# A change to a kernel

A Trainium2 kernel in Tile for eight cores. Each change is traced through the code before it is run; then its result is given, and at the end why.

## The reference

~~~python
import numpy as np
import jax
import jax.numpy as jnp
def _softmax(x, axis=-1):
    return jax.nn.softmax(x, axis=axis)
def _gelu(x):
    return jax.nn.gelu(x, approximate=True)
def _silu(x):
    return jax.nn.silu(x)
def _sigmoid(x):
    return jax.nn.sigmoid(x)
def _layernorm(x, axis=-1, eps=1e-05):
    m = jnp.mean(x, axis=axis, keepdims=True)
    v = jnp.var(x, axis=axis, keepdims=True)
    return (x - m) / jnp.sqrt(v + eps)
def _scatter_add(tgt, idx, src, axis=0):
    return tgt.at[idx].add(src)
def _segment_sum(src, seg, n):
    return jax.ops.segment_sum(src, seg, n)
kernel_name = 'mk_flamingo_gated_d1_seqx_r4_69a3da'
def setup_float32(seed: int=0):
    np.random.seed(seed)
    _w = jnp.asarray
    def _rec_inputs():
        import jax
        import jax.numpy as jnp
        _rk = jax.random.key(0)
        x = -0.000125 + 0.9999 * jax.random.normal(jax.random.fold_in(_rk, 1), (8, 256, 1024), jnp.float32)
        _lenS = 256 - jax.random.randint(jax.random.fold_in(_rk, 7), (8,), 0, max(1, 256 // 4) + 1, jnp.int32)
        _lenS2 = 256 - jax.random.randint(jax.random.fold_in(_rk, 8), (8,), 0, max(1, 256 // 4) + 1, jnp.int32)
        _ctx_4096P = jax.random.normal(jax.random.fold_in(_rk, 11), (8, 16, 1024), jnp.float32)
        _ctx_4096c = jax.random.dirichlet(jax.random.fold_in(_rk, 511), 0.3 * jnp.ones((16,), jnp.float32), (8, 256))
        _ctx_4096t = jnp.einsum('bsk,bkd->bsd', _ctx_4096c, _ctx_4096P)
        _ctx_4096t = _ctx_4096t * jax.lax.rsqrt(jnp.mean(jnp.square(_ctx_4096t)) + 1e-12) * 0.953939
        ctx_4096 = -1.52775e-05 + 0.999936 * (_ctx_4096t + 0.3 * jax.random.normal(jax.random.fold_in(_rk, 611), (8, 256, 1024), jnp.float32))
        _g = jax.random.normal(jax.random.fold_in(_rk, 9001), (2, 1), jnp.float32)
        _g = jnp.sign(_g) * jnp.maximum(jnp.abs(_g), 1.0) + (_g == 0) * 1.0
        g_xattn = _g[0]
        g_ffn = _g[1]
        return (x, ctx_4096, g_xattn, g_ffn)
    x, ctx_4096, g_xattn, g_ffn = _rec_inputs()
    def _L0_xattn_setup():
        import jax, jax.numpy as jnp
        import numpy as np
        B, C, D = (8, 256, 1024)
        GROUPS = 8
        ATTN_SCALE = 1.0
        RESID = 1.0
        EPS = 1e-05
        key = jax.random.key(0)
        ks = jax.random.split(key, 9)
        s = 1.0 / np.sqrt(C)
        return {'inp_q': jax.random.normal(ks[0], (B, C, D), jnp.float32), 'inp_k': jax.random.normal(ks[1], (B, C, D), jnp.float32), 'inp_v': jax.random.normal(ks[2], (B, C, D), jnp.float32), 'Wt': jax.random.normal(ks[3], (C, C), jnp.float32) * s, 'Wp': jax.random.normal(ks[4], (C, C), jnp.float32) * s, 'Wg': jax.random.normal(ks[5], (C, C), jnp.float32) * s, 'Wz': jax.random.normal(ks[6], (C, C // GROUPS), jnp.float32) * s, 'gn_w': jax.random.normal(ks[7], (C,), jnp.float32), 'gn_b': jax.random.normal(ks[8], (C,), jnp.float32)}
    _L0_xattn_all = _L0_xattn_setup()
    _L0_xattn_in = {k: v for k, v in _L0_xattn_all.items() if k in ('Wt', 'Wp', 'Wg', 'Wz', 'gn_w', 'gn_b')}
    del _L0_xattn_all
    def _L0_ffn_setup():
        import jax, jax.numpy as jnp
        import numpy as np
        IN_F = 1024
        OUT_F = 1024
        RANK = 8
        NUM_EXPERTS = 64
        TOP_K = 16
        ROUTER_DIM = 16
        ALPHA = 32
        SCALING = ALPHA / TOP_K
        BOTTLENECK = NUM_EXPERTS * RANK
        key = jax.random.key(0)
        ks = jax.random.split(key, 5)
        x = jax.random.normal(ks[0], (4, 1024, IN_F), dtype=jnp.float32)
        bound_a = float(np.sqrt(6.0 / IN_F))
        A_w = jax.random.uniform(ks[1], (BOTTLENECK, IN_F), jnp.float32, -bound_a, bound_a)
        B_w = jax.random.normal(ks[2], (OUT_F, BOTTLENECK), dtype=jnp.float32) * 0.02
        Wq_w = jax.random.normal(ks[3], (ROUTER_DIM, IN_F), dtype=jnp.float32) * 0.02
        keys = jax.random.normal(ks[4], (NUM_EXPERTS, ROUTER_DIM), dtype=jnp.float32) * 0.01
        return {'x': x, 'A_w': A_w, 'B_w': B_w, 'Wq_w': Wq_w, 'keys': keys}
    _L0_ffn_all = _L0_ffn_setup()
    _L0_ffn_in = {k: v for k, v in _L0_ffn_all.items() if k in ('A_w', 'B_w', 'Wq_w', 'keys')}
    del _L0_ffn_all
    return {'x': x, 'ctx_4096': ctx_4096, 'g_xattn': g_xattn, 'g_ffn': g_ffn, 'L0_xattn_Wt': _L0_xattn_in['Wt'], 'L0_xattn_Wp': _L0_xattn_in['Wp'], 'L0_xattn_Wg': _L0_xattn_in['Wg'], 'L0_xattn_Wz': _L0_xattn_in['Wz'], 'L0_xattn_gn_w': _L0_xattn_in['gn_w'], 'L0_xattn_gn_b': _L0_xattn_in['gn_b'], 'L0_ffn_A_w': _L0_ffn_in['A_w'], 'L0_ffn_B_w': _L0_ffn_in['B_w'], 'L0_ffn_Wq_w': _L0_ffn_in['Wq_w'], 'L0_ffn_keys': _L0_ffn_in['keys']}
def reference_float32(x, ctx_4096, g_xattn, g_ffn, L0_xattn_Wt, L0_xattn_Wp, L0_xattn_Wg, L0_xattn_Wz, L0_xattn_gn_w, L0_xattn_gn_b, L0_ffn_A_w, L0_ffn_B_w, L0_ffn_Wq_w, L0_ffn_keys):
    import jax
    import jax.numpy as jnp
    def _L0_xattn_ref(inp_q, inp_k, inp_v, Wt, Wp, Wg, Wz, gn_w, gn_b):
        import jax, jax.numpy as jnp
        import numpy as np
        B, C, D = (8, 256, 1024)
        GROUPS = 8
        ATTN_SCALE = 1.0
        RESID = 1.0
        EPS = 1e-05
        residual = inp_v * RESID
        t = jnp.einsum('oc,bcd->bod', Wt, inp_v)
        p = jnp.einsum('oc,bcd->bod', Wp, inp_q)
        g = jnp.einsum('oc,bcd->bod', Wg, inp_k)
        b, c, d = t.shape
        cg = c // GROUPS
        tg = t.reshape(b, GROUPS, cg * d)
        pg = p.reshape(b, GROUPS, cg * d)
        gg = g.reshape(b, GROUPS, cg * d)
        att = jnp.sum(pg * gg, axis=-1, keepdims=True) * ATTN_SCALE
        x = (att * tg).reshape(b, c, d)
        xg = x.reshape(b, GROUPS, cg, d)
        Wzg = Wz.reshape(GROUPS, cg, cg)
        y = jnp.einsum('goi,bgid->bgod', Wzg, xg).reshape(b, c, d)
        yg = y.reshape(b, GROUPS, cg * d)
        mu = jnp.mean(yg, axis=-1, keepdims=True)
        var = jnp.var(yg, axis=-1, keepdims=True)
        yn = ((yg - mu) * jax.lax.rsqrt(var + EPS)).reshape(b, c, d)
        return yn * gn_w[None, :, None] + gn_b[None, :, None] + residual
    def _L0_ffn_ref(x, A_w, B_w, Wq_w, keys):
        import jax, jax.numpy as jnp
        import numpy as np
        IN_F = 1024
        OUT_F = 1024
        RANK = 8
        NUM_EXPERTS = 64
        TOP_K = 16
        ROUTER_DIM = 16
        ALPHA = 32
        SCALING = ALPHA / TOP_K
        BOTTLENECK = NUM_EXPERTS * RANK
        q = jnp.einsum('bsd,rd->bsr', x, Wq_w)
        scores = jnp.einsum('bsr,er->bse', q, keys)
        top_vals, top_idx = jax.lax.top_k(scores, TOP_K)
        top_w = jax.nn.softmax(top_vals, axis=-1)
        gate = jnp.sum(jax.nn.one_hot(top_idx, NUM_EXPERTS, dtype=top_w.dtype) * top_w[..., None], axis=-2)
        z = jnp.einsum('bsd,nd->bsn', x, A_w)
        z = z.reshape(*z.shape[:-1], NUM_EXPERTS, RANK)
        z_gated = (z * gate[..., None]).reshape(*z.shape[:-2], BOTTLENECK)
        out = jnp.einsum('bsn,on->bso', z_gated, B_w) * SCALING
        return out
    x = x + jnp.tanh(g_xattn[0]) * _L0_xattn_ref(_layernorm(x, axis=-1), ctx_4096, ctx_4096, L0_xattn_Wt, L0_xattn_Wp, L0_xattn_Wg, L0_xattn_Wz, L0_xattn_gn_w, L0_xattn_gn_b)
    x = x + jnp.tanh(g_ffn[0]) * _L0_ffn_ref(_layernorm(x, axis=-1), L0_ffn_A_w, L0_ffn_B_w, L0_ffn_Wq_w, L0_ffn_keys)
    return x
_drawn_inputs = setup_float32
def setup_float32(seed=0):
    import zlib
    import numpy as np
    out = dict(_drawn_inputs(seed))
    spreads = {}
    factors = {}
    for name, (base, spread) in spreads.items():
        noise = np.random.default_rng([zlib.crc32(name.encode()), seed]).standard_normal(out[name].shape)
        drawn = base * np.exp(spread * noise) if base else spread * noise
        out[name] = jnp.asarray(drawn.astype(out[name].dtype))
    for name, factor in factors.items():
        out[name] = (out[name] * factor).astype(out[name].dtype)
    return out
def setup_inputs():
    return {k: jnp.asarray(v).astype(jnp.bfloat16) for k, v in setup_float32(0).items()}
def reference(**inputs):
    out = reference_float32(**{k: v.astype(jnp.float32) for k, v in inputs.items()})
    return jax.tree.map(lambda v: v.astype(jnp.bfloat16), out)
~~~

## The kernel

This version passes the check below.

~~~python
import concourse.bass as bass
from concourse import mybir
from concourse.libnrt import PhysicalAddress, get_dma_mask_from_physical, logical_to_physical_core_id
FP32 = mybir.dt.float32
BF16 = mybir.dt.bfloat16
ACT = mybir.ActivationFunctionType
ALU = mybir.AluOpType
ET = mybir.EngineType
P = 128
C, D, N, E, R = 256, 1024, 512, 64, 8
H = 512
AX = ("core_a", "core_b", "hbm")
ORDER = """
fill.4 cTp00 cTp01 cT00e cTp10 cT01e cTp11 cT10e xTp00 cT11e tgop xTp01 wzbg xT00e tgc01 S bn00 xT01e wzt M00
bn01 wzte tgc11 xTp10 xTp11 Sse xT10e wc ag0 bn11 wpp xve0 wce wgp bn10 M10 rx0 xT11e M01 SSg wgTe ag1 xve1
M11 tgc00 mh0 rx1 wpTe summ gates2 u00 gates hmg suma ml0 mh1 u01 sumb usq00 ml1 sumd T1h0 hc00 usq01 kt sumc
T1l0 kte tgc10 aS at0 gu0 qk aSe gvb0 ga0 u10 gwum gvc0 qke umg0 tfop saa0 bc2 u11 rch sac0 hc10 usq10 rs0
sab0 bS usq11 T1h1 sb0 bma0 T1l1 hc01 bSe su00 gu1 at1 gvb1 su01 ga1 x100 gvc1 rwb0 sab1 fill.1 xq000 saa1
var00 x101 res00 xq001 sac1 hc11 xq00e0 rs1 xq011 xq00e1 xq010 var01 xq01e1 umg1 xq01e0 sp00 sb1 bma1 bc3 tfg
sp01 vs0 su10 z000 mx0 r20 mr0 z010 sm0 my0 rt0 x110 ex0 z001 su11 ms0 ge0 xq10 rc0 z011 f0 xq10e zg00 var10
x111 sp10 zq00 zg01 xq11 zq00e var11 zq01 o0000 zq01e o0010 rwb1 xq11e o0011 vs1 o0001 y001 sp11 r21 o010 y000
mx1 mr1 o011 g0 rt1 my1 sm1 ms1 z100 y01 ex1 z101 ge1 z110 g1 rc1 f1 z111 zg10 zg11 zq10 zq10e zq11 o100 zq11e
o101 o110 y10 o111 g2 y11 g3
""".split()
ON_ACT = set("""
aSe cT00e cT01e cT10e mh0 mh1 qke su00 su01 su10 su11 wce wgTe xT00e xT01e xT10e xT11e xq00e0 xq10e xq11e
zq00e
""".split())
ON_POOL = set("""
gvc1 hc01 rt0 sac1 sb0 sb1 sumc sumd tfg tgc01 tgc10 tgc11 umg1 vs1 xve0
""".split())
MAPS=[]
def _names(nc):
    return {i.name:0 for i in type(nc).all_instructions(nc)}
def input_shard_spec():
    return {
        "x": (AX, None, None),
        "ctx_4096": (AX, None, None),
        "L0_ffn_A_w": (AX, None),
        "L0_ffn_B_w": (AX, None),
    }
def kernel(tc, ins, outs):
    nc = tc.nc
    out = outs[0]
    x_d = ins["x"][0]
    c_d = ins["ctx_4096"][0]
    v, s, g, te = nc.vector, nc.scalar, nc.gpsimd, nc.tensor
    HS = [slice(0, H), slice(H, D)]
    with tc.sbuf_pool(name="cst", bufs=1) as cp, tc.psum_pool(name="pa", bufs=7) as pa, tc.psum_pool(
        name="pw", bufs=1
    ) as pw:
        def ps(name, dt=FP32):
            return pa.tile([P, 512 if dt == FP32 else 1024], dt, name=name, tag="a")
        def sb(name, shape, dt=FP32):
            return cp.tile(shape, dt, name=name)
        def flat(t):
            return t.rearrange("p a b -> p (a b)")
        x_s = sb("x_s", [P, 2, D], BF16)
        c_s = sb("c_s", [P, 2, D], BF16)
        wt_n = sb("wt_n", [P, 2, C], BF16)
        wz_n = sb("wz_n", [P, 2, 32], BF16)
        wp_n = sb("wp_n", [P, 2, C], BF16)
        wg_n = sb("wg_n", [P, 2, C + 2], BF16)
        a_n = sb("a_n", [64, D], BF16)
        b_n = sb("b_n", [P, N], BF16)
        gnwb = sb("gnwb", [P, 2, 2], BF16)
        gts = sb("gts", [P, 2], BF16)
        keys_n = sb("keys_n", [E, 16], BF16)
        a_m = sb("a_m", [P, 576], BF16)
        a_r = sb("a_r", [P, 8, 576], BF16)
        wq_n = sb("wq_n", [16, P], BF16)
        b_m = sb("b_m", [P, 4, P], BF16)
        b_r = sb("b_r", [P, 8, 4, P], BF16)
        recv = sb("recv", [P, 8, 2, D], BF16)
        wu = sb("wu", [P, H], BF16)
        ident = sb("ident", [P, P], BF16)
        identf = sb("identf", [P, P])
        grp = sb("grp", [P, P])
        dum = sb("dum", [P, 2])
        mhalf = sb("mhalf", [P, 2])
        xT = sb("xT", [P, 8, C], BF16)
        cT = sb("cT", [P, 8, C + 2], BF16)
        with tc.collective(replica_groups=[list(range(8))], shared_outs=[a_r[:], b_r[:], recv[:]], sems=18) as cc, tc.manual_schedule():
            dma = nc.sync.dma_start
            def load(dst, nm):
                w = ins["L0_xattn_" + nm][:].rearrange("(t p) c -> p t c", p=P)
                dma(out=dst[:, :, 0 : w.shape[2]], in_=w)
            def rows_(dst, src, t, cols=slice(0, D)):
                dma(out=dst[:, t, cols], in_=src[t * P : (t + 1) * P, cols])
            for t in range(2):
                for h in range(2):
                    rows_(c_s, c_d, t, HS[h])
            rows_(x_s, x_d, 0, HS[0])
            rows_(x_s, x_d, 0, HS[1])
            load(wz_n, "Wz")
            load(wt_n, "Wt")
            rows_(x_s, x_d, 1, HS[0])
            rows_(x_s, x_d, 1, HS[1])
            load(wp_n, "Wp")
            load(wg_n, "Wg")
            dma(out=a_n[:], in_=ins["L0_ffn_A_w"][:])
            dma(out=b_n[:], in_=ins["L0_ffn_B_w"][:])
            with nc.allow_non_contiguous_dma(reason="tiny"):
                dma(out=keys_n[:], in_=ins["L0_ffn_keys"][:])
                dma(out=gnwb[:, 0, :], in_=ins["L0_xattn_gn_w"][:].rearrange("(t p) -> p t", p=P))
                dma(out=gnwb[:, 1, :], in_=ins["L0_xattn_gn_b"][:].rearrange("(t p) -> p t", p=P))
                dma(out=gts[:, 1:2], in_=ins["g_ffn"][:].partition_broadcast(P))
            v.memset(wu[:], 0.0)
            v.memset(dum[:], 0.0)
            s.activation(out=dum[:], in_=dum[:], func=ACT.Exp)
            g.memset(identf[:], 0.0)
            g.affine_select(out=identf[:], in_=identf[:], compare_op=ALU.not_equal, fill=1.0, base=0,
                            pattern=[[-1, P]], channel_multiplier=1)
            g.tensor_copy(out=ident[:], in_=identf[:])
            with nc.allow_non_contiguous_dma(reason="tiny"):
                g.dma_start(out=gts[:, 0:1], in_=ins["g_xattn"][:].partition_broadcast(P))
                pid = g.partition_id()
                g.dma_start(out=wq_n[:], in_=ins["L0_ffn_Wq_w"][:, bass.ds(pid * P, P)])
            v.memset(mhalf[:], -0.5)
            v.memset(grp[:], 0.0)
            for i in range(4):
                v.memset(grp[32 * i : 32 * i + 32, 32 * i : 32 * i + 32], 1.0 / 32.0)
            v.memset(cT[:, :, C : C + 2], 0.25)
            tiles = {}
            ops = {}
            def op(f):
                ops[f.__name__] = f
                return f
            def ev(name, dst, src):
                (s.copy if name in ON_ACT else v.tensor_copy)(out=dst, in_=src)
            def rpow(dst, src):
                g.tensor_tensor(out=dst, in0=src, in1=mhalf[:, 0 : dst.shape[1]], op=ALU.pow)
            def new(name, dt=FP32):
                tiles[name] = ps(name, dt)
                return tiles[name]
            def transp(name, n, src, rows=P, width=P):
                pt = new(name, BF16)
                for j in range(n):
                    te.transpose(pt[:, j * width : j * width + width], src(j), ident[0:width, 0:width])
                return pt
            def oct(pt):
                return pt[:].rearrange("p (a b) -> p a b", a=8)
            warm_t = pw.tile([P, H], FP32, name="warm_t", tag="w")
            def fill(n):
                for i in range(n):
                    te.matmul(warm_t[:], lhsT=wu[:, 0:P], rhs=wu[:], start=True, stop=True)
            def small(name, shape, dt=FP32):
                if name not in tiles:
                    tiles[name] = sb(name, shape, dt)
                return tiles[name]
            x1 = sb("x1", [P, 2, D], BF16)
            wzb = sb("wzb", [P, 2, P], BF16)
            wzT = sb("wzT", [P, 2, P], BF16)
            wcT_ = sb("wcT_", [P, 2, C], BF16)
            wpT_ = sb("wpT_", [P, 2, C], BF16)
            keysT = sb("keysT", [16, E], BF16)
            @op
            def wzbg():
                e = g if "wzbg" in ON_POOL else v
                for ot in range(2):
                    e.tensor_tensor(out=wzb[:, ot, :].rearrange("p (a b) -> p a b", a=4),
                                    in0=grp[:].rearrange("p (a b) -> p a b", a=4),
                                    in1=wz_n[:, ot, :].unsqueeze(1).to_broadcast([P, 4, 32]), op=ALU.mult)
            @op
            def wzt():
                transp("wzt", 2, lambda j: wzb[:, j, :])
            @op
            def wzte():
                s.activation(out=flat(wzT[:]), in_=tiles["wzt"][:, 0:256], func=ACT.Copy, scale=32.0)
            @op
            def wc():
                pt = new("wc")
                for ct in range(2):
                    for ot in range(2):
                        te.matmul(pt[:, ct * C + ot * P : ct * C + ot * P + P],
                                  lhsT=wt_n[:, ot, ct * P : ct * P + P], rhs=wzT[:, ot, :], start=True, stop=True)
            @op
            def wce():
                ev("wce", flat(wcT_[:]), tiles["wc"][:])
            @op
            def wpp():
                transp("wpp", 4, lambda j: wp_n[:, j % 2, (j // 2) * P : (j // 2) * P + P])
            @op
            def wpTe():
                ev("wpTe", flat(wpT_[:]), tiles["wpp"][:, 0:512])
            @op
            def aS():
                pt = new("aS", BF16)
                for j in range(8):
                    te.transpose(pt[:, j * 64 : j * 64 + 64], a_n[:, j * P : j * P + P], ident[0:64, 0:64])
            @op
            def aSe():
                ev("aSe", a_m[:, 0:512], tiles["aS"][:, 0:512])
            @op
            def kt():
                pt = new("kt", BF16)
                te.transpose(pt[0:16, 0:E], keys_n[:], ident[0:E, 0:E])
            @op
            def kte():
                src = tiles["kt"][0:16, 0:E]
                if "kte" in ON_ACT:
                    s.activation(out=keysT[:], in_=src, func=ACT.Copy, scale=32.0)
                else:
                    v.tensor_scalar(out=keysT[:], in0=src, scalar1=32.0, scalar2=None, op0=ALU.mult)
            @op
            def qk():
                pt = new("qk")
                te.matmul(pt[:, 0:E], lhsT=wq_n[:], rhs=keysT[:], start=True, stop=True)
            @op
            def qke():
                ev("qke", a_m[:, 512:576], tiles["qk"][:, 0:E])
            @op
            def bc2():
                cc.remote_dma_broadcast_einops(a_r[:], a_m[:], remote_sem=cc.sems[-2], repeat="R p f -> S p R f")
                cc.wait_inc(cc.sems[-2], 16, acquire=[a_r[:]])
            @op
            def bS():
                transp("bS", 4, lambda j: b_n[:, j * P : j * P + P])
            @op
            def bSe():
                ev("bSe", flat(b_m[:]), tiles["bS"][:, 0:512])
            @op
            def bc3():
                cc.remote_dma_broadcast_einops(b_r[:].rearrange("p r a b -> p r (a b)"), flat(b_m[:]),
                                               remote_sem=cc.sems[-1], repeat="R p f -> S p R f")
                cc.wait_inc(cc.sems[-1], 16, acquire=[b_r[:]])
            def wcT(ct, t):
                return wcT_[:, ct, t * P : t * P + P]
            def wpT(ct, t):
                return wpT_[:, ct, t * P : t * P + P]
            wgT = sb("wgT", [P, 2, C], BF16)
            @op
            def wgp():
                transp("wgp", 4, lambda j: wg_n[:, j % 2, (j // 2) * P : (j // 2) * P + P])
            @op
            def wgTe():
                ev("wgTe", flat(wgT[:]), tiles["wgp"][:, 0:512])
            tg = sb("tg", [P, 2])
            tf = sb("tf", [P, 1])
            xbn = sb("xbn", [P, 2, 12])
            xmv = sb("xmv", [P, 2, 2])
            xve = sb("xve", [P, 2])
            rx = sb("rx", [P, 2])
            SS = sb("SS", [P, 2, 2], BF16)
            Ss = sb("Ss", [P, 2])
            hm = sb("hm", [P, 2])
            hn = sb("hn", [P, 2])
            @op
            def tgop():
                s.activation(out=tg[:, 0:1], in_=gts[:, 0:1], func=ACT.Tanh)
            @op
            def tfop():
                s.activation(out=tg[:, 1:2], in_=gts[:, 1:2], func=ACT.Tanh)
            @op
            def tfg():
                e = g if "tfg" in ON_POOL else v
                e.tensor_scalar(out=tf[:], in0=tg[:, 1:2], scalar1=64.0, scalar2=None, op0=ALU.mult)
            @op
            def S():
                pt = new("S")
                for t in range(2):
                    for dt in range(8):
                        te.matmul(pt[:, t : t + 1], lhsT=cT[:, dt, t * P : t * P + P], rhs=cT[:, dt, C : C + 1],
                                  start=(dt == 0), stop=(dt == 7))
            @op
            def Sse():
                v.tensor_copy(out=Ss[:], in_=tiles["S"][:, 0:2])
            @op
            def SSg():
                g.tensor_copy(out=SS[:, :, 0], in_=Ss[:])
                g.tensor_tensor(out=SS[:, :, 1], in0=Ss[:], in1=SS[:, :, 0], op=ALU.subtract)
            @op
            def hmg():
                g.tensor_scalar(out=hm[:], in0=Ss[:], scalar1=tg[:, 0:1], scalar2=4.0 / D, op0=ALU.mult, op1=ALU.mult)
                g.tensor_tensor(out=hm[:], in0=hm[:], in1=xmv[:, :, 0], op=ALU.add)
                g.tensor_scalar(out=hn[:], in0=hm[:], scalar1=-1.0, scalar2=None, op0=ALU.mult)
            mh = sb("mh", [P, 2, C + 2], BF16)
            ml = sb("ml", [P, 2, C + 2], BF16)
            hc = sb("hc", [P, 2, D], BF16)
            ujk = sb("ujk", [P, H], BF16)
            ust = sb("ust", [P, 2, 4])
            nb = sb("nb", [P, 2])
            Gs = sb("Gs", [P, 4, 2])
            G1 = sb("G1", [P, 4])
            Gn = sb("Gn", [P, 2])
            @op
            def summ():
                pt = new("G")
                for k in range(2):
                    for t in range(2):
                        for ct in range(2):
                            te.matmul(pt[:, 4 * k + 2 * t : 4 * k + 2 * t + 2],
                                      lhsT=wcT(ct, t) if k else wgT[:, ct, t * P : t * P + P],
                                      rhs=SS[:, ct, :], start=(ct == 0), stop=(ct == 1))
            @op
            def suma():
                v.tensor_copy(out=flat(Gs[:]), in_=tiles["G"][:, 0:8])
            @op
            def sumb():
                e = g if "sumb" in ON_POOL else v
                e.tensor_tensor(out=G1[:], in0=Gs[:, :, 0], in1=Gs[:, :, 1], op=ALU.add)
            @op
            def sumc():
                e = g if "sumc" in ON_POOL else v
                for col, k in ((0, 4.0 / D), (1, 2.0 / D)):
                    e.tensor_scalar(out=ust[:, :, col], in0=G1[:, 2:4], scalar1=k, scalar2=None, op0=ALU.mult)
            @op
            def sumd():
                e = g if "sumd" in ON_POOL else v
                e.tensor_scalar(out=Gn[:], in0=G1[:, 0:2], scalar1=-1.0 / 64.0, scalar2=None, op0=ALU.mult)
                e.tensor_copy(out=wg_n[:, :, C], in_=Gn[:])
                e.tensor_tensor(out=wg_n[:, :, C + 1], in0=Gn[:], in1=wg_n[:, :, C], op=ALU.subtract)
            at = sb("at", [P, 2])
            junk = sb("junk", [P, C + 2], BF16)
            gwh = sb("gwh", [P, 2, 2])
            rc0 = sb("rc0", [P, 2])
            gwu = sb("gwu", [P, 2])
            sc = sb("sc", [P, 2])
            ck = sb("ck", [P, 2])
            @op
            def gates():
                e = g if "gates" in ON_POOL else v
                e.tensor_scalar(out=gwh[:, :, 0], in0=gnwb[:, 0, :], scalar1=tg[:, 0:1], scalar2=0.5, op0=ALU.mult,
                                op1=ALU.mult)
            @op
            def gates2():
                e = g if "gates2" in ON_POOL else v
                e.tensor_scalar(out=rc0[:], in0=gnwb[:, 1, :], scalar1=tg[:, 0:1], scalar2=None, op0=ALU.mult)
            @op
            def rch():
                g.tensor_tensor(out=rc0[:], in0=rc0[:], in1=hm[:], op=ALU.add)
            @op
            def gwum():
                g.tensor_scalar(out=gwu[:], in0=ust[:, :, 0], scalar1=-1.0, scalar2=None, op0=ALU.mult)
                g.tensor_tensor(out=gwh[:, :, 1], in0=gwu[:], in1=gwh[:, :, 0], op=ALU.mult)
            sq = sb("sq", [P, D], BF16)
            var = sb("var", [P, 2, 2])
            vsum = sb("vsum", [P, 2])
            r2 = sb("r2", [P, 2])
            def per_tile(t):
                tsl = slice(t * P, t * P + P)
                T = str(t)
                x1T = sb("x1T" + T, [P, 8, P], BF16)
                zg = sb("zg" + T, [P, N], BF16)
                zT = sb("zT" + T, [P, 4, P], BF16)
                y = sb("y" + T, [P, D], BF16)
                tiles["y" + T] = y
                gus = sb("gus" + T, [P, 3])
                gjk = sb("gjk" + T, [P, 2])
                gvr = sb("gvr" + T, [P, 1])
                rt = sb("rt" + T, [P, 1])
                av = sb("av" + T, [P, 1])
                aw = sb("aw" + T, [P, 2])
                umg = sb("umg" + T, [P, 1])
                rs = sb("rs" + T, [P, 1])
                m8 = sb("m8" + T, [P, 16])
                s1 = sb("s1" + T, [P, E])
                s2 = sb("s2" + T, [P, E])
                ex = sb("ex" + T, [P, E])
                sm = sb("sm" + T, [P, E])
                nm = sb("nm" + T, [P, 1])
                ge = sb("ge" + T, [P, E])
                ss = sb("ss" + T, [P, 1])
                f = sb("f" + T, [P, 1])
                def o(name):
                    def deco(fn):
                        ops[name] = fn
                        return fn
                    return deco
                def half_ops(h):
                    k = T + str(h)
                    d4 = slice(4 * h, 4 * h + 4)
                    def quad(pt):
                        return pt[:, 0:H].rearrange("p (a b) -> p a b", a=4)
                    @o("xTp" + k)
                    def _():
                        transp("xTp" + k, 4, lambda j: x_s[:, t, (4 * h + j) * P : (4 * h + j) * P + P])
                    @o("cTp" + k)
                    def _():
                        transp("cTp" + k, 4, lambda j: c_s[:, t, (4 * h + j) * P : (4 * h + j) * P + P])
                    @o("xT" + k + "e")
                    def _():
                        ev("xT" + k + "e", xT[:, d4, tsl], quad(tiles["xTp" + k]))
                    @o("cT" + k + "e")
                    def _():
                        ev("cT" + k + "e", cT[:, d4, tsl], quad(tiles["cTp" + k]))
                    @o("M" + k)
                    def _():
                        pt = new("M" + T) if h == 0 else tiles["M" + T]
                        for dt in range(4 * h, 4 * h + 4):
                            te.matmul(pt[:, 0 : C + 2], lhsT=xT[:, dt, tsl], rhs=cT[:, dt, :], start=(dt == 0),
                                      stop=(dt == 7))
                half_ops(0)
                half_ops(1)
                def bn_ops(h):
                    @o("bn" + T + str(h))
                    def _():
                        v.bn_stats(out=xbn[:, t, 6 * h : 6 * h + 6], in_=x_s[:, t, HS[h]])
                bn_ops(0)
                bn_ops(1)
                @o("ag" + T)
                def _():
                    v.bn_aggr(out=xmv[:, t, :], in_=xbn[:, t, :])
                @o("xve" + T)
                def _():
                    e = g if "xve" + T in ON_POOL else v
                    e.tensor_scalar(out=xve[:, t : t + 1], in0=xmv[:, t, 1:2], scalar1=1e-5, scalar2=None,
                                    op0=ALU.add)
                @o("rx" + T)
                def _():
                    rpow(rx[:, t : t + 1], xve[:, t : t + 1])
                def h_ops(h):
                    k = T + str(h)
                    hch = hc[:, t, HS[h]]
                    @o("tgc" + k)
                    def _():
                        ch = c_s[:, t, HS[h]]
                        if "tgc" + k in ON_POOL:
                            g.tensor_tensor(out=hch, in0=ch, in1=tg[:, 0:1].to_broadcast([P, H]), op=ALU.mult)
                        elif "tgc" + k in ON_ACT:
                            s.activation(out=hch, in_=ch, func=ACT.Identity, scale=tg[:, 0:1])
                        else:
                            v.tensor_scalar(out=hch, in0=ch, scalar1=tg[:, 0:1], scalar2=None, op0=ALU.mult)
                    @o("hc" + k)
                    def _():
                        e = g if "hc" + k in ON_POOL else v
                        e.tensor_tensor(out=hch, in0=hch, in1=x_s[:, t, HS[h]], op=ALU.add)
                h_ops(0)
                h_ops(1)
                @o("mh" + T)
                def _():
                    src = tiles["M" + T][:, 0 : C + 2]
                    if "mh" + T in ON_ACT:
                        s.activation(out=mh[:, t, :], in_=src, func=ACT.Identity, scale=rx[:, t : t + 1])
                    else:
                        v.tensor_scalar(out=mh[:, t, :], in0=src, scalar1=rx[:, t : t + 1], scalar2=None,
                                        op0=ALU.mult)
                def u_ops(h):
                    k = T + str(h)
                    @o("u" + k)
                    def _():
                        pt = new("u" + k)
                        for ct in range(2):
                            te.matmul(pt[:], lhsT=wcT(ct, t), rhs=c_s[:, ct, HS[h]], start=(ct == 0), stop=(ct == 1))
                    @o("usq" + k)
                    def _():
                        s.activation(out=ujk[:], in_=tiles["u" + k][:], func=ACT.Square, scale=1.0 / 64.0,
                                     accum_out=ust[:, t, 2 + h : 3 + h])
                    x1h = x1[:, t, HS[h]]
                    @o("su" + k)
                    def _():
                        if "su" + k in ON_ACT:
                            s.activation(out=x1h, in_=tiles["u" + k][:], func=ACT.Identity, scale=sc[:, t : t + 1],
                                         bias=nb[:, t : t + 1])
                        else:
                            v.tensor_scalar(out=x1h, in0=tiles["u" + k][:], scalar1=sc[:, t : t + 1],
                                            scalar2=nb[:, t : t + 1], op0=ALU.mult, op1=ALU.add)
                    @o("x1" + k)
                    def _():
                        v.tensor_tensor(out=x1h, in0=x1h, in1=hc[:, t, HS[h]], op=ALU.add)
                    def x1T_part(i):
                        q = 2 * h + i
                        n = "xq" + k + str(i)
                        @o(n)
                        def _():
                            transp(n, 2, lambda j: x1[:, t, (2 * q + j) * P : (2 * q + j) * P + P])
                        @o("xq" + k + "e" + str(i))
                        def _():
                            ev("xq" + k + "e" + str(i), flat(x1T[:, 2 * q : 2 * q + 2, :]), tiles[n][:, 0:C])
                    if t:
                        @o("xq" + k)
                        def _():
                            transp("xq" + k, 4, lambda j: x1[:, t, (4 * h + j) * P : (4 * h + j) * P + P])
                        @o("xq" + k + "e")
                        def _():
                            ev("xq" + k + "e", flat(x1T[:, 4 * h : 4 * h + 4, :]), tiles["xq" + k][:, 0:H])
                    else:
                        x1T_part(0)
                        x1T_part(1)
                    @o("sp" + k)
                    def _():
                        pt = new("sp" + T) if h == 0 else tiles["sp" + T]
                        for dt in range(4 * h, 4 * h + 4):
                            te.matmul(pt[:, 0:E], lhsT=x1T[:, dt, :], rhs=a_r[:, dt, 512:576], start=(dt == 0),
                                      stop=(dt == 7))
                    def z_part(c):
                        @o("z" + k + str(c))
                        def _():
                            zk = "z" + T + "ab"[c]
                            pt = new(zk) if h == 0 else tiles[zk]
                            for dt in range(4 * h, 4 * h + 4):
                                te.matmul(pt[:, 0:C], lhsT=x1T[:, dt, :],
                                          rhs=a_r[:, 4 * c : 4 * c + 4, dt * 64 : dt * 64 + 64],
                                          start=(dt == 0), stop=(dt == 7))
                    z_part(0)
                    z_part(1)
                u_ops(0)
                u_ops(1)
                @o("ml" + T)
                def _():
                    v.scalar_tensor_tensor(out=ml[:, t, :], in0=tiles["M" + T][:, 0 : C + 2],
                                           scalar=rx[:, t : t + 1], in1=mh[:, t, :], op0=ALU.mult, op1=ALU.subtract)
                def t1_ops(k, w):
                    @o("T1" + k + T)
                    def _():
                        pt = new("T1" + T) if k == "h" else tiles["T1" + T]
                        for ct in range(2):
                            te.matmul(pt[:, 0 : C + 2], lhsT=wpT(ct, t), rhs=w[:, ct, :],
                                      start=(k == "h" and ct == 0), stop=(k == "l" and ct == 1))
                t1_ops("h", mh)
                t1_ops("l", ml)
                @o("at" + T)
                def _():
                    v.scalar_tensor_tensor(out=junk[:], in0=tiles["T1" + T][:, 0 : C + 2], scalar=64.0,
                                           in1=wg_n[:, t, :], op0=ALU.mult, op1=ALU.mult, accum_out=at[:, t : t + 1])
                @o("gu" + T)
                def _():
                    pt = new("gp" + T)
                    te.matmul(pt[:, 0:4], lhsT=grp[:], rhs=ust[:, t, :], start=True, stop=True)
                @o("gvb" + T)
                def _():
                    v.tensor_copy(out=gus[:, 0:2], in_=tiles["gp" + T][:, 0:2])
                    v.tensor_scalar(out=gjk[:], in0=tiles["gp" + T][:, 2:4], scalar1=1.0, scalar2=0.0, op0=ALU.mult,
                                    op1=ALU.add, accum_out=gus[:, 2:3])
                @o("gvc" + T)
                def _():
                    e = g if "gvc" + T in ON_POOL else v
                    if e is v:
                        e.scalar_tensor_tensor(out=gvr[:], in0=gus[:, 1:2], scalar=gus[:, 1:2], in1=gus[:, 2:3],
                                               op0=ALU.mult, op1=ALU.subtract, reverse1=True)
                    else:
                        e.tensor_tensor(out=gvr[:], in0=gus[:, 1:2], in1=gus[:, 1:2], op=ALU.mult)
                        e.tensor_tensor(out=gvr[:], in0=gus[:, 2:3], in1=gvr[:], op=ALU.subtract)
                @o("ga" + T)
                def _():
                    te.matmul(new("ga" + T)[:, 0:1], lhsT=grp[:], rhs=at[:, t : t + 1], start=True, stop=True)
                def ga_():
                    return tiles["ga" + T][:, 0:1]
                @o("saa" + T)
                def _():
                    v.scalar_tensor_tensor(out=av[:], in0=ga_(), scalar=ga_(), in1=gvr[:], op0=ALU.mult, op1=ALU.mult)
                @o("sab" + T)
                def _():
                    v.tensor_tensor(out=aw[:], in0=ga_().to_broadcast([P, 2]), in1=gwh[:, t, :], op=ALU.mult)
                @o("sac" + T)
                def _():
                    e = g if "sac" + T in ON_POOL else v
                    e.tensor_scalar(out=av[:], in0=av[:], scalar1=0.0, scalar2=1e-5, op0=ALU.max, op1=ALU.add)
                @o("rs" + T)
                def _():
                    rpow(rs[:], av[:])
                @o("sb" + T)
                def _():
                    e = g if "sb" + T in ON_POOL else v
                    e.tensor_tensor(out=sc[:, t : t + 1], in0=aw[:, 0:1], in1=rs[:], op=ALU.mult)
                @o("umg" + T)
                def _():
                    e = g if "umg" + T in ON_POOL else v
                    e.tensor_tensor(out=umg[:], in0=ust[:, t, 0:1], in1=gus[:, 0:1], op=ALU.subtract)
                @o("rwb" + T)
                def _():
                    v.scalar_tensor_tensor(out=ck[:, t : t + 1], in0=umg[:], scalar=sc[:, t : t + 1],
                                           in1=rc0[:, t : t + 1], op0=ALU.mult, op1=ALU.add)
                @o("bma" + T)
                def _():
                    v.scalar_tensor_tensor(out=nb[:, t : t + 1], in0=rs[:], scalar=aw[:, 1:2], in1=hn[:, t : t + 1],
                                           op0=ALU.mult, op1=ALU.add)
                def var_ops(h):
                    @o("var" + T + str(h))
                    def _():
                        s.activation(out=sq[:, HS[h]], in_=x1[:, t, HS[h]], func=ACT.Square,
                                     accum_out=var[:, t, h : h + 1])
                var_ops(0)
                var_ops(1)
                vst = vsum[:, t : t + 1]
                @o("rt" + T)
                def _():
                    e = g if "rt" + T in ON_POOL else v
                    e.tensor_tensor(out=rt[:], in0=r2[:, t : t + 1], in1=tf[:], op=ALU.mult)
                @o("vs" + T)
                def _():
                    if "vs" + T in ON_POOL:
                        g.tensor_tensor(out=vst, in0=var[:, t, 0:1], in1=var[:, t, 1:2], op=ALU.add)
                        g.tensor_scalar(out=vst, in0=vst, scalar1=1e-5 * D, scalar2=None, op0=ALU.add)
                    else:
                        v.scalar_tensor_tensor(out=vst, in0=var[:, t, 0:1], scalar=1e-5 * D, in1=var[:, t, 1:2],
                                               op0=ALU.add, op1=ALU.add)
                @o("r2" + T)
                def _():
                    rpow(r2[:, t : t + 1], vsum[:, t : t + 1])
                @o("mx" + T)
                def _():
                    v.max(out=m8[:, 0:8], in_=tiles["sp" + T][:, 0:E])
                @o("mr" + T)
                def _():
                    v.match_replace(out=s1[:], in_to_replace=m8[:, 0:8], in_values=tiles["sp" + T][:, 0:E],
                                    imm_value=-3e38)
                @o("my" + T)
                def _():
                    v.max(out=m8[:, 8:16], in_=s1[:])
                @o("ms" + T)
                def _():
                    v.match_replace(out=s2[:], in_to_replace=m8[:, 8:16], in_values=s1[:], imm_value=-3e38)
                if t == 0:
                    @o("sm" + T)
                    def _():
                        v.tensor_scalar(out=sm[:], in0=tiles["sp" + T][:, 0:E], scalar1=m8[:, 0:1], scalar2=None,
                                        op0=ALU.subtract)
                    @o("ex" + T)
                    def _():
                        s.activation(out=ex[:], in_=sm[:], func=ACT.Exp, scale=r2[:, t : t + 1])
                else:
                    @o("sm" + T)
                    def _():
                        g.tensor_tensor(out=nm[:], in0=m8[:, 0:1], in1=r2[:, t : t + 1], op=ALU.mult)
                        g.tensor_scalar(out=nm[:], in0=nm[:], scalar1=-1.0, scalar2=None, op0=ALU.mult)
                    @o("ex" + T)
                    def _():
                        s.activation(out=ex[:], in_=tiles["sp" + T][:, 0:E], func=ACT.Exp, bias=nm[:],
                                     scale=r2[:, t : t + 1])
                @o("ge" + T)
                def _():
                    v.scalar_tensor_tensor(out=ge[:], in0=s2[:], scalar=-2.9e38, in1=ex[:], op0=ALU.is_le,
                                           op1=ALU.mult, accum_out=ss[:])
                @o("rc" + T)
                def _():
                    v.reciprocal(out=f[:], in_=ss[:])
                @o("f" + T)
                def _():
                    v.tensor_tensor(out=f[:], in0=f[:], in1=rt[:], op=ALU.mult)
                def g_ops(h):
                    k = T + str(h)
                    zsl, esl = slice(h * C, h * C + C), slice(h * 32, h * 32 + 32)
                    @o("zg" + k)
                    def _():
                        v.scalar_tensor_tensor(
                            out=zg[:, zsl].rearrange("p (e r) -> p e r", r=R),
                            in0=tiles["z" + T + "ab"[h]][:, 0:C].rearrange("p (e r) -> p e r", r=R), scalar=f[:],
                            in1=ge[:, esl].unsqueeze(2).to_broadcast([P, 32, R]), op0=ALU.mult, op1=ALU.mult)
                    @o("zq" + k)
                    def _():
                        transp("zq" + k, 2, lambda j: zg[:, (2 * h + j) * P : (2 * h + j) * P + P])
                    @o("zq" + k + "e")
                    def _():
                        ev("zq" + k + "e", flat(zT[:, 2 * h : 2 * h + 2, :]), tiles["zq" + k][:, 0:C])
                    def o_mm(pt, first, j, blocks):
                        for nt in range(2 * j, 2 * j + 2):
                            te.matmul(pt, lhsT=zT[:, nt, :], rhs=b_r[:, blocks, nt, :], start=(first and nt == 0),
                                      stop=(nt == 3))
                    def o_part(j):
                        @o("o" + k + str(j))
                        def _():
                            pt = tiles["o" + k] if j else new("o" + k)
                            o_mm(pt[:], True, j, slice(4 * h, 4 * h + 4))
                    def o_quarter(c, j):
                        n = "o" + k + str(c)
                        @o(n + str(j))
                        def _():
                            pt = tiles[n] if j or not c else new(n)
                            o_mm(pt[:, 0:C], bool(c), j, slice(4 * h + 2 * c, 4 * h + 2 * c + 2))
                    ckt = ck[:, t : t + 1]
                    if k == "00":
                        @o("res" + k)
                        def _():
                            te.matmul(new("o000")[:, 0:C], lhsT=ident[:], rhs=x1[:, t, 0:C], start=True, stop=False)
                        for c in range(2):
                            for j in range(2):
                                o_quarter(c, j)
                        @o("y000")
                        def _():
                            s.activation(out=y[:, 0:C], in_=tiles["o000"][:, 0:C], func=ACT.Identity, bias=ckt)
                        @o("y001")
                        def _():
                            v.scalar_tensor_tensor(out=y[:, C:H], in0=tiles["o001"][:, 0:C], scalar=ckt,
                                                   in1=x1[:, t, C:H], op0=ALU.add, op1=ALU.add)
                    else:
                        o_part(0)
                        o_part(1)
                        @o("y" + k)
                        def _():
                            v.scalar_tensor_tensor(out=y[:, HS[h]], in0=tiles["o" + k][:], scalar=ckt,
                                                   in1=x1[:, t, HS[h]], op0=ALU.add, op1=ALU.add)
                g_ops(0)
                g_ops(1)
            per_tile(0)
            per_tile(1)
            GROUPS = [(1,), (2, 4), (3, 5), (6, 7)]
            GROUP_OF = {r: i for i, grp_ in enumerate(GROUPS) for r in grp_}
            def gather(t, h):
                rows = slice(t * P, t * P + P)
                y = tiles["y" + str(t)]
                for arm in tc.SwitchCoreId([ET.Pool, ET.SP]):
                    rank = arm.logical % 8
                    root = PhysicalAddress.from_phys(
                        logical_to_physical_core_id(arm.logical - rank, arm.node_id_4, trn_type="TRN2"))
                    if rank:
                        mask = get_dma_mask_from_physical(arm.pa.phys, root.phys)
                        if GROUP_OF[rank] > 1:
                            ends = y[0:1, HS[h].start : HS[h].stop : H - 1]
                            g.tensor_copy(out=ends, in_=ends)
                        cc.remote_dma(recv[:, rank, t, HS[h]], y[:, HS[h]],
                                      remote_sem=cc.sems[8 * t + 4 * h + GROUP_OF[rank]], pid=root.pnc,
                                      routing_id=root.rid, dma_engine_mask=mask)
                    else:
                        def others(k, i):
                            ranks = GROUPS[i]
                            rk = slice(ranks[0], ranks[-1] + 1, max(1, ranks[-1] - ranks[0]))
                            cc.wait_inc(cc.sems[8 * t + 4 * k + i], sum(16 if r < 4 else 8 for r in ranks),
                                        acquire=[recv[:, r, t, HS[k]] for r in ranks])
                            dma(out=out[rk, rows, HS[k]].rearrange("b p d -> p b d"), in_=recv[:, rk, t, HS[k]])
                        cc.wait_entry_barrier(synchronizes=[recv[:, :, t, HS[h]]])
                        dma(out=out[0, rows, HS[h]], in_=y[:, HS[h]])
                        if t:
                            late = ()
                        else:
                            late = (2, 3)
                        if h and not t:
                            for i in late:
                                others(0, i)
                        for i in range(len(GROUPS)):
                            if h or i not in late:
                                others(h, i)
            for t in range(2):
                for h in range(2):
                    ops["g" + str(2 * t + h)] = lambda t=t, h=h: gather(t, h)
            for name in ORDER:
                if name[0:5] == "fill.":
                    fill(int(name[5:]))
                else:
                    b0=_names(nc)
                    ops.pop(name)()
                    ml_=[int(x[2:]) for x in _names(nc) if x not in b0]
                    MAPS.append("%s:%d-%d"%(name,min(ml_),max(ml_)))
            for q_ in range(0,len(MAPS),8): print("MAP "+" ".join(MAPS[q_:q_+8]))
            assert not ops, ops.keys()
~~~

## The check

Each version is built for the chip and then run in the instruction-level simulator with its race detector on. The run must end, and the outputs must be finite and agree with the reference within bounds. A version can fail by a data race, a semaphore race, a deadlock, NaN or inf, wrong values, a read of memory that it has not written, or a refusal by the build. The simulator fills memory that was never written with NaN and refuses most reads of bytes that still belong to an earlier tile. Tile gives a tile its slot at its first write; tiles of one tag take their slots in the order in which the code first writes them, while other ready work may be reordered; a deadlock over slots is found when the kernel is built.

## Change 1, to the kernel above

~~~diff
--- before.py
+++ after.py
@@ -11,23 +11,22 @@
 H = 512
 AX = ("core_a", "core_b", "hbm")
 ORDER = """
-fill.4 cTp00 cTp01 cT00e cTp10 cT01e cTp11 cT10e xTp00 cT11e tgop xTp01 wzbg xT00e tgc01 S bn00 xT01e wzt M00
-bn01 wzte tgc11 xTp10 xTp11 Sse xT10e wc ag0 bn11 wpp xve0 wce wgp bn10 M10 rx0 xT11e M01 SSg wgTe ag1 xve1
-M11 tgc00 mh0 rx1 wpTe summ gates2 u00 gates hmg suma ml0 mh1 u01 sumb usq00 ml1 sumd T1h0 hc00 usq01 kt sumc
-T1l0 kte tgc10 aS at0 gu0 qk aSe gvb0 ga0 u10 gwum gvc0 qke umg0 tfop saa0 bc2 u11 rch sac0 hc10 usq10 rs0
-sab0 bS usq11 T1h1 sb0 bma0 T1l1 hc01 bSe su00 gu1 at1 gvb1 su01 ga1 x100 gvc1 rwb0 sab1 fill.1 xq000 saa1
-var00 x101 res00 xq001 sac1 hc11 xq00e0 rs1 xq011 xq00e1 xq010 var01 xq01e1 umg1 xq01e0 sp00 sb1 bma1 bc3 tfg
-sp01 vs0 su10 z000 mx0 r20 mr0 z010 sm0 my0 rt0 x110 ex0 z001 su11 ms0 ge0 xq10 rc0 z011 f0 xq10e zg00 var10
-x111 sp10 zq00 zg01 xq11 zq00e var11 zq01 o0000 zq01e o0010 rwb1 xq11e o0011 vs1 o0001 y001 sp11 r21 o010 y000
-mx1 mr1 o011 g0 rt1 my1 sm1 ms1 z100 y01 ex1 z101 ge1 z110 g1 rc1 f1 z111 zg10 zg11 zq10 zq10e zq11 o100 zq11e
-o101 o110 y10 o111 g2 y11 g3
+fill.4 cTp00 cTp01 cT00e cTp10 cT01e cTp11 cT10e xTp00 cT11e tgop xTp01 wzbg xT00e tgc10 S bn01 xT01e wzt M00
+Sse wzte bn00 tgc00 xTp10 xTp11 xT10e wc ag0 bn11 wpp SSg xT11e wgp M10 bn10 xve0 wce rx0 M01 wgTe ag1 tgc11
+M11 xve1 hc00 mh0 rx1 summ hc10 wpTe u00 suma gates ml0 mh1 hmg u01 sumb tgc01 usq00 ml1 T1h0 gates2 kt aS
+usq01 sumd sumc T1l0 T1h1 kte gwum aSe at0 gu0 qk T1l1 gvb0 qke ga0 tfop gvc0 u11 bc2 tfg saa0 rch sac0 u10
+at1 usq11 rs0 sab0 hc01 ga1 bS usq10 sb0 bma0 hc11 su00 su01 fill.1 gu1 gvb1 bSe x100 gvc1 x101 fill.2 xq000
+var00 bc3 xq001 saa1 xq010 xq00e0 xq011 sac1 xq00e1 var01 xq01e0 rs1 xq01e1 sp00 sab1 sp01 sb1 vs0 res00 bma1
+umg0 z001 mx0 r20 su10 mr0 sm0 z000 umg1 my0 rt0 ex0 ms0 x110 z010 su11 ge0 xq10 rc0 f0 z011 zg00 xq10e x111
+var10 zq00 zg01 sp10 xq11 var11 zq00e zq01 rwb0 o0010 zq01e o0000 xq11e vs1 o0011 o0001 r21 y001 sp11 o010
+y000 mx1 mr1 o011 g0 my1 rt1 ms1 sm1 z100 y01 z101 ex1 ge1 z110 g1 rc1 f1 rwb1 z111 zg10 zg11 zq10 zq10e zq11
+o100 zq11e o101 o110 y10 o111 g2 y11 g3
 """.split()
 ON_ACT = set("""
-aSe cT00e cT01e cT10e mh0 mh1 qke su00 su01 su10 su11 wce wgTe xT00e xT01e xT10e xT11e xq00e0 xq10e xq11e
-zq00e
+aSe bSe kte mh0 mh1 qke su01 su10 su11 wce wgTe wpTe xT00e xT01e xT10e xT11e xq10e
 """.split())
 ON_POOL = set("""
-gvc1 hc01 rt0 sac1 sb0 sb1 sumc sumd tfg tgc01 tgc10 tgc11 umg1 vs1 xve0
+gates gates2 gvc1 hc11 rt0 rt1 sac1 sb0 sb1 sumc tfg tgc00 tgc10 umg0 umg1 vs1 xve0 xve1
 """.split())
 MAPS=[]
 def _names(nc):
@@ -61,14 +60,14 @@
         wz_n = sb("wz_n", [P, 2, 32], BF16)
         wp_n = sb("wp_n", [P, 2, C], BF16)
         wg_n = sb("wg_n", [P, 2, C + 2], BF16)
-        a_n = sb("a_n", [64, D], BF16)
+        a_n = sb("a_n", [P, D], BF16)
         b_n = sb("b_n", [P, N], BF16)
         gnwb = sb("gnwb", [P, 2, 2], BF16)
         gts = sb("gts", [P, 2], BF16)
-        keys_n = sb("keys_n", [E, 16], BF16)
+        keys_n = sb("keys_n", [P, P], BF16)
         a_m = sb("a_m", [P, 576], BF16)
         a_r = sb("a_r", [P, 8, 576], BF16)
-        wq_n = sb("wq_n", [16, P], BF16)
+        wq_n = sb("wq_n", [P, P], BF16)
         b_m = sb("b_m", [P, 4, P], BF16)
         b_r = sb("b_r", [P, 8, 4, P], BF16)
         recv = sb("recv", [P, 8, 2, D], BF16)
@@ -82,6 +81,9 @@
         cT = sb("cT", [P, 8, C + 2], BF16)
         with tc.collective(replica_groups=[list(range(8))], shared_outs=[a_r[:], b_r[:], recv[:]], sems=18) as cc, tc.manual_schedule():
             dma = nc.sync.dma_start
+            v.memset(keys_n[:], 0.0)
+            v.memset(wq_n[:], 0.0)
+            v.memset(a_n[64:P, :], 0.0)
             def load(dst, nm):
                 w = ins["L0_xattn_" + nm][:].rearrange("(t p) c -> p t c", p=P)
                 dma(out=dst[:, :, 0 : w.shape[2]], in_=w)
@@ -98,10 +100,10 @@
             rows_(x_s, x_d, 1, HS[1])
             load(wp_n, "Wp")
             load(wg_n, "Wg")
-            dma(out=a_n[:], in_=ins["L0_ffn_A_w"][:])
+            dma(out=a_n[0:64, :], in_=ins["L0_ffn_A_w"][:])
             dma(out=b_n[:], in_=ins["L0_ffn_B_w"][:])
             with nc.allow_non_contiguous_dma(reason="tiny"):
-                dma(out=keys_n[:], in_=ins["L0_ffn_keys"][:])
+                dma(out=keys_n[0:E, 0:16], in_=ins["L0_ffn_keys"][:])
                 dma(out=gnwb[:, 0, :], in_=ins["L0_xattn_gn_w"][:].rearrange("(t p) -> p t", p=P))
                 dma(out=gnwb[:, 1, :], in_=ins["L0_xattn_gn_b"][:].rearrange("(t p) -> p t", p=P))
                 dma(out=gts[:, 1:2], in_=ins["g_ffn"][:].partition_broadcast(P))
@@ -115,7 +117,7 @@
             with nc.allow_non_contiguous_dma(reason="tiny"):
                 g.dma_start(out=gts[:, 0:1], in_=ins["g_xattn"][:].partition_broadcast(P))
                 pid = g.partition_id()
-                g.dma_start(out=wq_n[:], in_=ins["L0_ffn_Wq_w"][:, bass.ds(pid * P, P)])
+                g.dma_start(out=wq_n[0:16, :], in_=ins["L0_ffn_Wq_w"][:, bass.ds(pid * P, P)])
             v.memset(mhalf[:], -0.5)
             v.memset(grp[:], 0.0)
             for i in range(4):
@@ -153,7 +155,7 @@
             wzT = sb("wzT", [P, 2, P], BF16)
             wcT_ = sb("wcT_", [P, 2, C], BF16)
             wpT_ = sb("wpT_", [P, 2, C], BF16)
-            keysT = sb("keysT", [16, E], BF16)
+            keysT = sb("keysT", [P, E], BF16)
             @op
             def wzbg():
                 e = g if "wzbg" in ON_POOL else v
@@ -185,19 +187,19 @@
                 ev("wpTe", flat(wpT_[:]), tiles["wpp"][:, 0:512])
             @op
             def aS():
-                pt = new("aS", BF16)
+                pt = new("aS")
                 for j in range(8):
-                    te.transpose(pt[:, j * 64 : j * 64 + 64], a_n[:, j * P : j * P + P], ident[0:64, 0:64])
+                    te.matmul(pt[:, j * 64 : j * 64 + 64], lhsT=a_n[:, j * P : j * P + P], rhs=ident[:, 0:64],
+                              start=True, stop=True)
             @op
             def aSe():
                 ev("aSe", a_m[:, 0:512], tiles["aS"][:, 0:512])
             @op
             def kt():
-                pt = new("kt", BF16)
-                te.transpose(pt[0:16, 0:E], keys_n[:], ident[0:E, 0:E])
+                te.matmul(new("kt")[:, 0:E], lhsT=keys_n[:], rhs=ident[:, 0:E], start=True, stop=True)
             @op
             def kte():
-                src = tiles["kt"][0:16, 0:E]
+                src = tiles["kt"][:, 0:E]
                 if "kte" in ON_ACT:
                     s.activation(out=keysT[:], in_=src, func=ACT.Copy, scale=32.0)
                 else:
~~~

### Trace

1. Hunks in the diff's order.
 - `ORDER` is replaced: emission order of all ops, including writers of the seven-slot PSUM tag "a". `fill.2` is new.
 - `ON_ACT`: the cT evictions, xT-part evictions `xq00e0`, `xq00e`-type names, `su00` and `zq00e` move to VectorE; `bSe`, `kte`, `wpTe` move to ScalarE.
 - `ON_POOL`: adds `gates gates2 hc11 rt1 tgc00 umg0 xve1`, drops `hc01 sumd tgc01 tgc11`.
 - `a_n`, `keys_n`, `wq_n` become 128 partitions; three memsets are added; three DMAs are narrowed to subranges.
 - `keysT` becomes `[P, E]`.
 - `aS` and `kt` become fp32 matmuls against `ident`; `kte` reads all 128 partitions.

2. Is `ORDER` complete? `ops.pop(name)()` raises on a repeat, and `assert not ops` on an omission. The shared ops occur once each: wzbg, wzt, wzte, wc, wce, wpp, wpTe, aS, aSe, kt, kte, qk, qke, bc2, bS, bSe, bc3, wgp, wgTe, tgop, tfop, tfg, S, Sse, SSg, hmg, summ, suma to sumd, gates, gates2, rch, gwum. Over both tiles, four each of xTp, cTp, their evictions, M, bn, tgc, hc, u, usq, su, x1, sp, zg, zq and zq-e, and eight z. The xq set is six transposes and six evictions. The o set is `res00`, four quarters and six parts; there are five y and g0 to g3. The scalar chains (at, gu, gvb, gvc, ga, saa, sab, sac, rs, sb, umg, rwb, bma, vs, r2, rt, mx, mr, my, ms, sm, ex, ge, rc, f) occur for 0 and 1. No gap or repeat.

3. Does any op read bytes before they are written? Early part: `tgc10` follows `tgop`. `S` follows all four cT evictions. `M00` follows xT00e, cT00e, cT10e. `ag0` follows bn01 and bn00, and `ag1` follows bn11 and bn10. `rx0` follows `xve0`. `wc` follows `wzte`. `summ` needs wgT, wcT_ and SS: `wgTe`, `wce`, `SSg` all precede it. `hmg` follows Sse, tgop and both ag. `T1h0` reads both mh slices and wpT_: mh0, mh1, wpTe precede. `T1l0` follows ml0 and ml1.

4. Middle: `at0` reads `wg_n[:, t, :]` up to column C+1, which `sumd` writes; `sumd` comes first. `gwum` follows `sumc` and `gates`. `gu0` reads all four `ust` columns of tile 0: usq00, usq01, sumc precede. `gu1` follows usq11 and usq10. `rch` follows gates2 and hmg. `su00` follows sb0 and bma0. `x100`/`x101` follow hc00/hc01; `x110`/`x111` follow hc10/hc11. `bc2` follows aSe and qke; `bc3` follows bSe.

5. Late: is `ck` column 0 ready now that `umg0` moved far down? The order is `umg0 … rwb0 … y001 … y000`, so it is. `rwb1` precedes y01's successors y10 and y11. `rt0` follows `r20` and `tfg`; `rt1` follows `r21`. `ge0` follows ms0 and ex0. `zg01` follows `z011`, `zg00` follows `z010`. `o0010` and `o0000` use nt 0 and 1 after zq00e; `o0011` and `o0001` use nt 2 and 3 after zq01e. `g0` follows both y00 halves, `g1` follows y01, `g2` y10, `g3` y11. Closed.

6. Do the seven PSUM slots close into a cycle? Live tiles are counted in the new order. The start peaks at 2 through the transposes, then S, wzt, M0 make 3. By `M10`: M0, wc, wpp, wgp, M1 = 5. After wce, wgTe: M0, wpp, M1; `summ` makes 4, wpTe frees, `u00` 4, suma and ml0 free. `T1h0`, `kt`, `aS`: u00, u01, T10, kt, aS = 5; `T1h1` makes 6. kte, aSe, at0 free three; gp0 and qk bring 5; gvb0 and qke leave u00, u01, T11. Then ga0, `u11`, `u10` make 6.

7. Continuing: at1 leaves 5, sab0 leaves the four u tiles, `ga1` and `bS` make 6. su00 and su01 leave ga1, bS, u11, u10; gp1 makes 5; gvb1 and bSe leave 3. xq000, xq001, xq010 make 6; one eviction, then xq011 makes 6 again. The evictions leave 3; sp0 makes 4, sab1 frees ga1, o000 4, z0b 5. su10 and sm0 free two, z0a 4. The output section reaches o000, sp1, xq11, zq01, o001 = 5. The tail stays at or below 4. The maximum is 6, under `bufs=7`, so no first write waits on a reader emitted after it.

8. Do the quarter accumulations survive the swapped order o0010 before o0000? `res00` starts o000 with `start=True`, and the two o0000/o0001 calls have `first=False`. o001 is a separate tile in a separate bank, and the zero region of a starting matmul is its own bank (the Trainium skill, PSUM page). `z001` before `z000` likewise opens two different tiles, each with dt 0 first.

9. New `aS`: `pt = new("aS")` is fp32 [128,512], and eight outputs of 64 columns fill exactly 512 words, one bank. Output [m, n] is the sum over p of `a_n[p, j*P+m] * ident[p, n]` = a_n[n, j*P+m], n below 64. This equals the transpose. Could eight `start=True` matmuls in one bank harm each other? A starting matmul clears bits, not data (PSUM page), and none of the eight accumulates, so the finished columns stay.

10. The contraction now covers partitions 64 to 127 of `a_n`, which the DMA does not write. `v.memset(a_n[64:P, :], 0.0)` writes them and the DMA writes 0:64; every byte has a writer. `keys_n` and `wq_n` are memset whole before their DMAs write `[0:E, 0:16]` and `[0:16, :]`. The code order memset then DMA on overlapping bytes is a write-after-write that Tile orders across engines.

11. `kt`: output [m, n] = keys_n[n, m] for n below 64, zero for m from 16 up. `kte` writes all of keysT [128,64], on ScalarE as `ACT.Copy, scale=32.0`, reading fp32 PSUM. bf16 values pass through fp32 unchanged, and scaling by 32 is exact. `qk` contracts 128 rows; rows 16 up are zero on both sides, so the product is the former one. `aSe` copies `[:, 0:512]`, all written.

12. Engine legality of the moves. On Pool: gates, gates2, hc11, rt1, tgc00, umg0, xve1 touch gnwb, tg, gwh, rc0, hc, x_s, c_s, r2, tf, rt, ust, gus, umg, xmv, xve, all SBUF; no PSUM operand reaches GpSimd. `gates` uses a pointer scalar plus an immediate, the form of `hmg`. On VectorE: sumd writes bf16 `wg_n` from SBUF; cT evictions read one PSUM input. `bSe` and `wpTe` on ScalarE read bf16 PSUM, which that engine may read at any dtype.

13. Neighbours of moved Pool work: does a Pool wait in `bc2` or `bc3` block something a peer needs? Each sends before its `cc.wait_inc`, and the data sent comes from aSe/qke or bSe, whose producers precede. Semaphores, their counts and the bc2, bc3, g0 to g3 order are unchanged. hc11's reader x111 and hc01's reader x101 follow their writers, so the engine change is an ordinary dependency.

14. Weighing: no fault was met. The riskiest new access is the 128-row read of `a_n`, `keys_n` and `wq_n`; the three memsets close it. The second risk, PSUM slots, closes at a peak of 6 of 7. What remains is builder or collective behaviour that the printed lines do not show. The forecast is a pass.

Verdict before the run: it passes the check (chance of passing: 90 in 100).

### Result

The version passed the check.

## Why change 1 passed

A near version gave wrong values:

~~~text
AssertionError: relative error 3.134200e-02 > 2e-2
assert 0.031341996512561664 < 0.02
~~~

From that version to this one:

~~~diff
--- before.py
+++ after.py
@@ -82,4 +82,7 @@
         with tc.collective(replica_groups=[list(range(8))], shared_outs=[a_r[:], b_r[:], recv[:]], sems=18) as cc, tc.manual_schedule():
             dma = nc.sync.dma_start
+            v.memset(keys_n[:], 0.0)
+            v.memset(wq_n[:], 0.0)
+            v.memset(a_n[64:P, :], 0.0)
             def load(dst, nm):
                 w = ins["L0_xattn_" + nm][:].rearrange("(t p) c -> p t c", p=P)
@@ -116,7 +119,4 @@
                 pid = g.partition_id()
                 g.dma_start(out=wq_n[0:16, :], in_=ins["L0_ffn_Wq_w"][:, bass.ds(pid * P, P)])
-            v.memset(keys_n[:], 0.0)
-            v.memset(wq_n[:], 0.0)
-            v.memset(a_n[64:P, :], 0.0)
             v.memset(mhalf[:], -0.5)
             v.memset(grp[:], 0.0)
~~~

The easiest break was the new zero fill. `kt`, `qk` and `aS` now contract 128 partitions, while the DMAs fill only `keys_n[0:E, 0:16]`, `wq_n[0:16, :]` and `a_n[0:64, :]`; without the fill the matmuls would read bytes that were never written, which fails the check. The three `v.memset` calls supply the zeros, and they stand before the loads.

The order is what counts. Both writers touch the same bytes of `keys_n` and `wq_n`; Tile tracks write-after-write in the order of the code, so the later writer's data stays.

In the near version the memsets follow the DMAs and wipe both loaded operands. `kt` and `qk` then give zeros, `qke` copies a zero block into `a_m[:, 512:576]`, and `bc2` broadcasts it. Every router score is zero, so the gate weights no longer depend on the token. Everything is finite and ordered, hence only `relative error 3.134200e-02 > 2e-2`. The memset of `a_n[64:P, :]` does no damage in either place, since its DMA writes only rows 0 to 63. The rule comes from the code and from Tile's dependency tracking; the message confirms wrong values without naming the lines.

The trace in hindsight. The forecast was right. Step 10 decided it: "code order memset then DMA on overlapping bytes" is exactly what the near version reverses. Steps 9 and 11 complete it, since the identity products reproduce the transposes and rows 16 up are zero on both sides of `qk`.

Step 13 has a false premise if its "a Pool wait in `bc2` or `bc3`" means the `cc.wait_inc`. `cc.wait_inc` by default executes nothing and holds no engine; later accesses to `a_r` or `b_r` wait. Its conclusion stands. Step 1 misstates one list: of the `xq` evictions only `xq00e0` and `xq11e` leave ScalarE, and `xq10e` stays there; nothing later rests on it.

The slot recount in steps 6 and 7 holds: a peak of 6 of 7. The pass settles step 14's remaining doubt for the simulator and build; a chip was not run.

To carry over. When an operand is padded to 128 partitions with a zero fill and a partial load that touch the same bytes, check that the fill stands before the load in the code: Tile keeps the written order of such writes, so a later fill erases the data and gives finite wrong values.
